# A change to a kernel

A Trainium2 kernel in raw Bass. Each change is traced through the code before it is run; then its result is given, and at the end why.

## The inputs

From the reference program:

~~~python
kernel_name = 'mk_cond_seq_d4_seqx_r4_4664d1'
~~~

The reference program's inputs, by name, type and shape:

~~~text
x: float32 [16, 256, 256]
condB_dt: float32 [16]
itok_B_0_15: int32 [16]
condB_t: float32 [16]
itok_B_34_63: int32 [16]
fside_Bx16xSxS_0: float32 [16, 16, 256, 256]
mask_Bx1xSxS_bk0: bool [16, 1, 256, 256]
L0_cond_A_grid: float32 [2, 256, 256]
L0_cond_B_grid: float32 [3, 256, 256]
L1_cond_down_W: float32 [64, 256]
L1_cond_down_b: float32 [64]
L1_cond_up_W: float32 [256, 64]
L1_cond_up_b: float32 [256]
L1_cond_expert_W: float32 [16, 64, 64]
L1_cond_expert_b: float32 [16, 64]
L1_cond_domain_emb: float32 [16, 64]
L1_cond_ln_gamma: float32 [256]
L1_cond_ln_beta: float32 [256]
L2_cond_W1: float32 [128, 512]
L2_cond_b1: float32 [512]
L2_cond_W2: float32 [512, 512]
L2_cond_b2: float32 [512]
L2_cond_Wsc: float32 [512, 256]
L2_cond_bsc: float32 [256]
L2_cond_Wsh: float32 [512, 256]
L2_cond_bsh: float32 [256]
L2_cond_gamma: float32 [256, 256]
L2_cond_beta: float32 [256, 256]
L2_cond_W_in: float32 [256, 256]
L2_cond_b_in: float32 [256]
L2_cond_W_out: float32 [256, 256]
L2_cond_b_out: float32 [256]
L3_cond_W_ada: float32 [256, 512]
L3_cond_b_ada: float32 [512]
L3_cond_Wq: float32 [256, 256]
L3_cond_bq: float32 [256]
L3_cond_Wk: float32 [256, 256]
L3_cond_bk: float32 [256]
L3_cond_Wv: float32 [256, 256]
L3_cond_bv: float32 [256]
L3_cond_Wo: float32 [256, 256]
L3_cond_bo: float32 [256]
L3_cond_W1: float32 [256, 1024]
L3_cond_b1: float32 [1024]
L3_cond_W2: float32 [1024, 256]
L3_cond_b2: float32 [256]
L3_cond_g2: float32 [256]
L3_cond_beta2: float32 [256]
~~~

## The kernel

This version passes the check below. Parts that the changes do not touch are left out, as marked.

~~~python
from contextlib import ExitStack
import numpy as np
import concourse.bass as bass
from concourse import mybir
ALU = mybir.AluOpType
ACT = mybir.ActivationFunctionType
AXX = mybir.AxisListType.X
F32 = mybir.dt.float32
BF16 = mybir.dt.bfloat16
I32 = mybir.dt.int32
U8 = mybir.dt.uint8
P = 128
B, S, D = 16, 256, 256
PAIRS = B // 2
H, DH = 16, 16
A, E = 64, 16
EROW = 32
FF = 1024
FB = FF // P
# ... lines 20 to 24 left out
VW = DH + 1
CH = 2
NCH = 2 * H // CH
RING = 4
LEAD = 1
HEADS = 2 * H
Q_PART = [0, 0, 1, 0, 2, 1]
K_PART = [0, 1, 0, 2, 0, 1]
STACK = len(Q_PART) * DH
MAGIC = 12582912.0
PI2_A = 6.28125
# ... lines 36 to 50 stand in the diff
def window(ap, offset, dims):
    first = list(ap.ap[0])
    return bass.AP(ap.tensor, ap.offset + offset, [first] + [list(d) for d in dims])
def adapter_to_attention_kernel(nc, i, out):
    with ExitStack() as keep:
        def sb(name, shape, dt=F32):
            return keep.enter_context(nc.sbuf_tensor(name, shape, dt))
        def sem(name):
            return keep.enter_context(nc.semaphore(name))
# ... lines 60 to 62 left out
        gradT = sb("gradT", [P, 2, S])
        lapT = sb("lapT", [P, 2, S])
# ... lines 65 to 70 left out
        gammaT = sb("gammaT", [P, 2, S])
        betaT = sb("betaT", [P, 2, S])
        w_in = sb("w_in", [P, 2, D])
        w_out = sb("w_out", [P, 2, D])
        wq, wk, wv, wo = (sb(n, [P, 2, D]) for n in ("wq", "wk", "wv", "wo"))
        w1 = sb("w1", [P, 2, FF])
# ... lines 77 to 89 stand in the diff
            (w_out, "L2_cond_W_out"), (wq, "L3_cond_Wq"), (wk, "L3_cond_Wk"), (wv, "L3_cond_Wv"),
            (wo, "L3_cond_Wo"), (w1, "L3_cond_W1"), (w2, "L3_cond_W2"), (gammaT, "gammaT"),
            (betaT, "betaT"),
        ]
        COLUMN_LOADS = [(b_in, "L2_cond_b_in"), (bk, "L3_cond_bk"), (g2, "L3_cond_g2"),
                        (beta2, "L3_cond_beta2"), (b1, "L3_cond_b1")]
# ... lines 96 to 102 stand in the diff
        p_a0, p_b0, p_b1, p_b2, p_u, p_w, X1, X3, x1 = (bufs[:, n] for n in range(9))
        def as_feature(t):
            return t[:, :, :].rearrange("p (c b) s -> p c (b s)", c=2)
# ... lines 106 to 109 left out
        xs = p_b2
        x2 = p_u
# ... lines 112 to 115 left out
        x3 = x1
        xn3 = p_b1
# ... lines 118 to 120 left out
        parts = [part_room[:, w * 12 * D:(w + 1) * 12 * D].rearrange("p (j n) -> p j n", j=3) for w in range(2)]
# ... lines 122 to 124 left out
        qs = sb("q_stack", [P, H * 2 * S], BF16)
        ks = sb("k_stack", [P, H * 2 * S], BF16)
        stacks = [t[0:STACK, :].rearrange("p (h n) -> p h n", h=H) for t in (qs, ks)]
        ffT = sb("ffT", [P, FB, 2 * S])
        x4T_hold = sb("x4T_hold", [P, 2, 2 * S])
        x4T = sb("x4T", [P, 2, 2 * S])
        V = sb("V", [P, 4, H, VW])
        bias = sb("bias", [P, RING, CH * 2, S])
        mask_raw = sb("mask_raw", [P, 4, S], U8)
        mask_add = sb("mask_add", [P, 4, S], BF16)
        Sn = sb("Sn", [P, 2, 2, S])
# ... lines 136 to 147 stand in the diff
        gs = sb("gs", [P, 2, 2])
        var = sb("var", [P, 4])
        rstd = sb("rstd", [P, 4])
        nmr = sb("nmr", [P, 2])
        back_stats, back_mv, back_var, back_rstd = (
# ... lines 153 to 162 stand in the diff
        prods = sem("prods")
        l0_in, l0_mm, x1_pre, x1_ok, x1_tr, x1T_ok = (
            sem(n) for n in ("l0_in", "l0_mm", "x1_pre", "x1_ok", "x1_tr", "x1T_ok"))
        down_mm, hid_ok, exp_mm, expT_ok, up_mm, res1_ok = (
            sem(n) for n in ("down_mm", "hid_ok", "exp_mm", "expT_ok", "up_mm", "res1_ok"))
        var_ok, rstd_ok = sem("var_ok"), sem("rstd_ok")
        back_var_ok, back_rstd_ok = sem("back_var_ok"), sem("back_rstd_ok")
        V_moved, held = sem("V_moved"), sem("held")
        mstat_ok, mstat_mm, mstat_read = sem("mstat_ok"), sem("mstat_mm"), sem("mstat_read")
        x2_ok, x2_tr, norm_ok, xnT_ok, affine_ok, y_ok = (
# ... lines 173 to 187 stand in the diff
        mask_in = i["mask_Bx1xSxS_bk0"].rearrange("(i b) o (c p) k -> i p (b o c) k", b=2, p=P)
        side_in = i["fside_Bx16xSxS_0"].rearrange("(i b) h (c p) k -> i p (b h c) k", b=2, p=P)
        sel_in = sel_dram.rearrange("(i b) a o -> i a b o", b=2)
        cond_in = cond[:, :, :].rearrange("p (i b) n -> p i (b n)", b=2)
        part_out = part_dram.rearrange("w j (c p) n -> w p j c n", p=P)
        part_in = part_dram.rearrange("w j (h d) n -> w j d h n", d=DH)
        def bc(ap, n):
            return window(ap, 0, [[0, n], list(ap.ap[1])])
        block = keep.enter_context(nc.Block())
        def run(eng, turn, front, back):
            front(0, None)
# ... lines 199 to 217 left out
        def _(sp):
# ... lines 219 to 224 left out
            def turn(j, first, last):
                for c in range(NCH):
                    if c == 2 and not last:
                        sp.wait_ge(x1_pre, LEAD + j + 1)
                        load_front(j + 1)
                    if c == RING and not last:
                        sp.wait_ge(x4T_ok, LEAD + j + 1)
                        sp.wait_ge(mask_ok, LEAD + j + 1)
                        load_small(j + 1)
                    if not first or c >= RING:
                        sp.wait_ge(biased, LEAD + j * (2 * HEADS) + 2 * CH * (c - RING + 1))
# ... lines 236 to 244 left out
        def _(pool):
            links = {}
            def add_mask(j, c):
# ... lines 248 to 251 left out
                nc.gpsimd.tensor_tensor(t, t, bc(m, CH), ALU.add).then_inc(masked, 1)
            def next_mask(j):
                pool.wait_ge(mask_loaded, (j + 1) * 16)
                pool.wait_ge(masked, LEAD + j * NCH)
                pool.nop(nofuse=True)
                nc.gpsimd.tensor_scalar(mask_add[:, :, :], mask_raw[:, :, :], NEG, None, ALU.mult).then_inc(mask_ok, 1)
                pool.wait_ge(mask_ok, LEAD + j + 1)
# ... lines 259 to 264 left out
            def front(j, n):
                def at(step):
                    return n is None or AT[step] == n
# ... lines 268 to 272 left out
                if at("prods"):
                    pool.wait_ge(f_loaded, (j + 1) * 16)
                    if not isinstance(j, int) or j > 0:
                        pool.wait_ge(V_ok, j)
                    for dst, grid in ((p_a0, gA0), (p_b1, gB1)):
                        nc.gpsimd.tensor_tensor(dst[:, :, :].rearrange("p (b c) y -> p b (c y)", b=2),
                                                F[:, :, :].rearrange("p (b c) y -> p b (c y)", b=2),
                                                bc(grid[:, :, :].rearrange("p c y -> p (c y)"), 2),
                                                ALU.mult).then_inc(prods, 1)
                if at("down"):
                    pool.wait_ge(x1_ok, j + 1)
# ... lines 284 to 295 stand in the diff
                    link.end()
            def back(j, n):
                def at(step):
                    return n is None or AT[step] == n
                if at("x5"):
# ... lines 301 to 307 stand in the diff
                for n in range(SLOTS):
                    if n % CH == 1 and 2 <= n // CH + 2 < NCH:
                        add_mask(j, n // CH + 2)
                    if with_back:
                        back(j - 1, n)
                    if with_front:
                        front(j + 1, n)
                if with_front:
                    next_mask(j + 1)
            nc.gpsimd.memset(V[:, :, :, DH:VW], 1.0).then_inc(ones_set, 1)
            for s in (mask_ok, masked):
                pool.sem_inc(s, LEAD)
# ... lines 320 to 322 left out
        def _(dve):
# ... lines 324 to 342 left out
            def whole_stats(link, pieces):
# ... lines 344 to 353 left out
                nc.vector.tensor_tensor(ms[:, :, 1], ms[:, :, 1], mv[:, 0:2, 1], ALU.add).then_inc(mstat_ok, 1)
            def whole_var(link, j, k):
                dve.wait_ge(mstat_mm, j * 2 + k + 1)
                nc.vector.tensor_copy(gs[:, :, :].rearrange("p b n -> p (b n)"), G[:, 0, 0:4]).then_inc(mstat_read, 1)
# ... lines 358 to 360 left out
            def whole_nmr(link, j, k):
                dve.wait_ge(rstd_ok, j * 4 + k + 2)
                link(nc.vector.tensor_tensor(nmr[:, :], gs[:, :, 0], rstd[:, 0:2], ALU.mult))
                nc.vector.tensor_scalar(nmr[:, :], nmr[:, :], -1.0, None, ALU.mult).then_inc(norm_ok, 1)
            def affine(link, t, j, k):
# ... lines 366 to 368 left out
                be = window(betaT[:, :, :], 0, [[S, 2], [0, 2], [1, S]])
                link(nc.vector.tensor_tensor(v, v, g, ALU.mult))
                nc.vector.tensor_tensor(v, v, be, ALU.add).then_inc(affine_ok, 1)
            inner, left, right = slice(1, D - 1), slice(0, D - 2), slice(2, D)
            def front(j, n):
                def at(step):
                    return n is None or AT[step] == n
                if n is None or n == 0:
                    links["f"] = Links(dve, "front", j)
                link = links["f"]
                if at("prods"):
                    dve.wait_ge(f_loaded, (j + 1) * 16)
                    if not isinstance(j, int) or j > 0:
# ... lines 382 to 387 stand in the diff
                    nc.vector.tensor_tensor(X1[:, :, inner], p_b2[:, :, right], p_b2[:, :, left], ALU.subtract)
                    link(nc.vector.tensor_tensor(X3[:, :, inner], p_u[:, :, right], p_w[:, :, left], ALU.add))
                    dve.wait_ge(prods, 2 * j + 2)
                    nc.vector.tensor_tensor(X1[:, :, inner], X1[:, :, inner], p_a0[:, :, inner], ALU.subtract)
                    nc.vector.tensor_tensor(X3[:, :, inner], X3[:, :, inner], p_b1[:, :, inner], ALU.subtract)
                if at("edges"):
                    link(nc.vector.tensor_copy(edge_f[:, :, :].rearrange("p t (e j) -> p t e j", e=2),
                                               window(F[:, :, :], 0, [[D, 4], [D - 4, 2], [1, 4]])))
                    for m, e in enumerate((edge1, edge3)):
                        ins = nc.vector.tensor_tensor(
                            edge_p[:, m, :, :].rearrange("p (b c) j -> p b (c j)", b=2),
                            edge_f[:, :, :].rearrange("p (b c) j -> p b (c j)", b=2),
                            bc(e[:, :, :].rearrange("p c j -> p (c j)"), 2), ALU.mult)
                    link(ins)
                    for m, x in enumerate((X1, X3)):
                        ins = nc.vector.tensor_reduce(window(x[:, :, :], 0, [[D, 4], [D - 1, 2]]),
                                                      edge_p[:, m, :, :].rearrange("p t (e j) -> p t e j", e=2),
                                                      AXX, ALU.add)
# ... lines 406 to 412 stand in the diff
                    link(ins)
                    dve.wait_ge(cond_loaded, (j + 1) * 16)
                    for b in range(2):
                        ins = nc.vector.scalar_tensor_tensor(
                            out=x1[:, 2 * b:2 * b + 2, :], in0=X3[:, 2 * b:2 * b + 2, :],
                            scalar=cp[:, b, C_DT:C_DT + 1], in1=F[:, 2 * b:2 * b + 2, :],
                            op0=ALU.mult, op1=ALU.add)
                    ins.then_inc(x1_pre, 1)
                if at("xs"):
                    dve.wait_ge(up_mm, j + 1)
                    dve.wait_ge(res1_ok, j + 1)
                    link(nc.vector.tensor_tensor(xs[:, :, :], Gt, res1[:, :, :], ALU.add))
                    row_stats(link, xs, stats, mv, var[:, 0:4], var_ok)
                if at("x2"):
                    dve.wait_ge(rstd_ok, j * 4 + 1)
# ... lines 428 to 437 stand in the diff
                if at("aff0"):
                    affine(link, x2T, j, 0)
                if at("z"):
                    dve.wait_ge(win_mm, j + 1)
                    for c in range(2):
# ... lines 443 to 449 stand in the diff
                if at("aff1"):
                    affine(link, zT, j, 1)
                if at("x3"):
                    dve.wait_ge(wout_mm, j + 1)
                    dve.wait_ge(x2b_ok, j + 1)
                    link(nc.vector.tensor_tensor(x3[:, :, :], Gt, x2b[:, :, :], ALU.add))
                    row_stats(link, x3, stats, mv, var[:, 0:4], var_ok)
                if at("xn3"):
                    dve.wait_ge(rstd_ok, j * 4 + 4)
                    row_norm(xn3, x3, mv, rstd).then_inc(xn3_ok, 1)
                for w in range(2):
                    if at("qk"[w]):
                        dve.wait_ge(qk_ok, 2 * j + w + 1)
# ... lines 463 to 466 left out
                        nc.vector.tensor_tensor(pt[:, 2], rest[w], pt[:, 1], ALU.subtract).then_inc(split_ok, 1)
                if at("v"):
                    dve.wait_ge(qkv_mm, 3 * j + 3)
                    nc.vector.tensor_tensor(V_next[:, :, :], Gt, bc(bv[:, :], 4), ALU.add).then_inc(V_ok, 1)
                    link.end()
            def back(j, n):
                def at(step):
                    return n is None or AT[step] == n
                if n is None or n == 0:
                    links["b"] = Links(dve, "back", j)
                link = links["b"]
                if at("x5"):
                    dve.wait_ge(wo_mm, LEAD + j + 1)
                    dve.wait_ge(stored, LEAD + 16 * j)
                    link(nc.vector.tensor_tensor(x5[:, :, :], Gt, bc(bo[:, :], 4), ALU.add))
                    row_stats(link, x5, back_stats, back_mv, back_var[:, :, 0], back_var_ok)
# ... lines 483 to 492 stand in the diff
                dve.wait_ge(masked, LEAD + j * NCH + c + 1)
                dve.wait_ge(score_mm, j * HEADS + n + 1)
                dve.wait_ge(prob_ok, LEAD + j * HEADS + max(n - 1, 0))
                dve.nop(nofuse=True)
                for q in range(2):
                    nc.vector.tensor_tensor_reduce(
# ... lines 499 to 534 stand in the diff
                        dve.wait_ge(x4T_ok, LEAD + j + 1)
                        dve.wait_ge(wo_mm, LEAD + j)
# ... lines 537 to 545 stand in the diff
        @block.scalar
        def _(act):
            def evac(dst, src, done_sem, scale=1.0, b=0.0):
                ins = nc.scalar.activation(dst, src, ACT.Identity, bias=b, scale=scale)
                if done_sem is not None:
                    ins.then_inc(done_sem, 1)
            def front(j, n):
                def at(step):
                    return n is None or AT[step] == n
                if at("x1"):
                    act.wait_ge(x1_pre, LEAD + j + 1)
                    nc.scalar.activation(x1[:, :, :], x1[:, :, :], ACT.Relu).then_inc(x1_ok, 1)
# ... lines 558 to 560 left out
                if at("down"):
                    act.wait_ge(down_mm, j + 1)
                    nc.scalar.activation(hidT, G[0:A, 0, :], ACT.Gelu, bias=down_b[:, 0:1]).then_inc(hid_ok, 1)
# ... lines 564 to 568 left out
                for k in range(2):
# ... lines 570 to 578 left out
                    if at(("aff0", "aff1")[k]):
                        act.wait_ge(affine_ok, 2 * j + k + 1)
                        src = (x2T, zT)[k]
                        for c in range(2):
                            for b in range(2):
                                ins = nc.scalar.activation(
                                    yT[:, c, b * S:(b + 1) * S], src[:, c, b * S:(b + 1) * S], ACT.Silu,
                                    bias=cp[:, b, C_SHIFT + c:C_SHIFT + c + 1],
                                    scale=cp[:, b, C_SCALE + c:C_SCALE + c + 1])
                        ins.then_inc(y_ok, 1)
                if at("x3_turn"):
                    act.wait_ge(x3_tr, j + 1)
                    if not isinstance(j, int) or j > 0:
                        act.wait_ge(held, j)
                    for c in range(2):
                        for b in range(2):
                            evac(x4T[:, c, b * S:(b + 1) * S], G[:, c, b * S:(b + 1) * S],
                                 x4T_ok if c and b else None, scale=cp[:, b, C_ONESC + c:C_ONESC + c + 1],
                                 b=cp[:, b, C_SHIFT3 + c:C_SHIFT3 + c + 1])
                for w in range(2):
                    if at("qk"[w]):
                        act.wait_ge(qkv_mm, 3 * j + w + 1)
# ... lines 601 to 618 stand in the diff
                if at("ctx"):
                    act.wait_ge(ctx_tr, LEAD + j + 1)
                    evac(ctxT[:, :, :], G[:, :, :], ctxT_ok)
                if at("hn_turn"):
                    act.wait_ge(hn_tr, j + 1)
# ... lines 624 to 636 stand in the diff
                    h = n - HEAD0
                    if 0 <= h < HEADS:
                        act.wait_ge(pt_tr, LEAD + j * HEADS + max(h - 2, 0))
                        for q in range(2):
                            act.wait_ge(biased, LEAD + j * 2 * HEADS + 2 * h + q + 1)
                            ins = nc.scalar.activation(Pr[:, h % 3, q, :], Sn[:, h % 2, q, :], ACT.Exp,
# ... lines 643 to 663 stand in the diff
        def _(pe):
            def turned(src):
                for t in range(4):
                    for c in range(2):
                        ins = pe.transpose(G[:, c, t * P:(t + 1) * P], src[:, t, c * P:(c + 1) * P], ident[:, :])
                return ins
            def by_feature(w, xT):
                for m in range(2):
                    for c in range(2):
                        ins = pe.matmul(G[:, m, :], w[:, c, m * P:(m + 1) * P], xT[:, c, :],
                                        start=(c == 0), stop=(c == 1))
                return ins
            def by_token(w, xT):
                for t in range(4):
                    for c in range(2):
                        ins = pe.matmul(Gt[:, t, :], xT[:, c, t * P:(t + 1) * P], w[:, c, :],
                                        start=(c == 0), stop=(c == 1))
                return ins
            def average(j, k):
                pe.wait_ge(mstat_ok, 2 * j + k + 1)
                pe.matmul(G[:, 0, 0:4], mean_mat[:, :], ms[:, :, :].rearrange("p b n -> p (b n)"),
                          start=True, stop=True).then_inc(mstat_mm, 1)
# ... lines 686 to 703 stand in the diff
                if at("down"):
                    pe.wait_ge(x1T_ok, j + 1)
                    for c in range(2):
                        ins = pe.matmul(G[0:A, 0, :], downT[:, c, :], x1T[:, c, :], start=(c == 0), stop=(c == 1))
                    ins.then_inc(down_mm, 1)
                if at("expert"):
                    pe.wait_ge(hid_ok, j + 1)
                    wait_alone(pe, ew_loaded, (j + 1) * 16)
                    for b in range(2):
                        ins = pe.matmul(G[0:A, 1, b * S:(b + 1) * S], ew[:, b, :], hidT[:, b * S:(b + 1) * S],
# ... lines 714 to 722 left out
                if at("x2_turn"):
                    pe.wait_ge(mstat_read, 2 * j + 1)
                    turned(x2).then_inc(x2_tr, 1)
                if at("w_in"):
                    pe.wait_ge(y_ok, 2 * j + 1)
                    by_feature(w_in, yT).then_inc(win_mm, 1)
                if at("avg1"):
                    average(j, 1)
                if at("w_out"):
                    pe.wait_ge(mstat_read, 2 * j + 2)
                    pe.wait_ge(y_ok, 2 * j + 2)
                    by_token(w_out, yT).then_inc(wout_mm, 1)
                if at("x3_turn"):
                    pe.wait_ge(xn3_ok, j + 1)
                    turned(xn3).then_inc(x3_tr, 1)
                if at("q"):
                    pe.wait_ge(x4T_ok, LEAD + j + 1)
                    by_feature(wq, x4T).then_inc(qkv_mm, 1)
                if at("k"):
                    pe.wait_ge(qk_ok, 2 * j + 1)
                    by_feature(wk, x4T).then_inc(qkv_mm, 1)
                if at("v"):
                    pe.wait_ge(qk_ok, 2 * j + 2)
                    by_token(wv, x4T).then_inc(qkv_mm, 1)
            def back(j, n):
# ... lines 748 to 754 stand in the diff
                    pe.wait_ge(ctxT_ok, j + 1)
                    pe.wait_ge(held, j + 1)
                    for t in range(4):
                        for c in range(2):
                            pe.matmul(Gt[:, t, :], ctxT[:, c, t * P:(t + 1) * P], wo[:, c, :],
                                      start=(c == 0), stop=False)
                        for c in range(2):
                            ins = pe.matmul(Gt[:, t, c * P:(c + 1) * P], x4T_hold[:, c, t * P:(t + 1) * P],
                                            ident[:, :], start=False, stop=(c == 1))
                    ins.then_inc(wo_mm, 1)
# ... lines 765 to 787 stand in the diff
                pe.wait_ge(biased, LEAD + j * 2 * HEADS + 2 * max(h - 1, 0))
                for q in range(2):
                    ins = pe.matmul(SP_[:, h % 2, q * S:(q + 1) * S],
                                    stacks[0][:, hh, b * S + q * P:b * S + (q + 1) * P],
                                    stacks[1][:, hh, b * S:(b + 1) * S], start=True, stop=True)
# ... lines 793 to 799 stand in the diff
                                           Pr[:, m % 3, q, c * P:(c + 1) * P], ident[:, :])
# ... lines 801 to 822 stand in the diff
                        turn_p(j, h - LAG_T)
                    if with_back:
                        back(j - 1, n)
                    if with_front:
                        front(j + 1, n)
                    if 0 <= h - LAG_V < HEADS:
                        times_v(j, h - LAG_V)
# ... lines 830 to 835 stand in the diff
        def sb(name, shape, dt=F32):
            return ctx.enter_context(nc.sbuf_tensor(name, shape, dt))
        def sem(name):
            return ctx.enter_context(nc.semaphore(name))
        ident, mean_mat, half_neg, cond, sel_dram = (k[n] for n in ("ident", "mean_mat", "half_neg", "cond", "sel_dram"))
        w_loaded = k["w_loaded"]
# ... lines 842 to 867 left out
        tab_zero, c_loaded, small, id_ok, enc_ok, sin_ok, se_ok = (
            sem(n) for n in ("tab_zero", "c_loaded", "small", "id_ok", "enc_ok", "sin_ok", "se_ok"))
        h1_mm, h1_ok, h2_mm, h2_ok, cond_mm, sel_mm, sel_ok, sel_stored, chain, idn, acts = (
            sem(n) for n in ("h1_mm", "h1_ok", "h2_mm", "h2_ok", "cond_mm", "sel_mm", "sel_ok", "sel_stored", "chain", "idn", "acts"))
        cond_zero = sem("cond_zero")
# ... lines 873 to 918 left out
        def _(act):
            for dst, name in k["WEIGHT_LOADS"]:
                act.dma_start(dst[:, :, :], mat(name)).then_inc(w_loaded, 16)
            for dst, name in k["COLUMN_LOADS"] + [(k["bq"], "L3_cond_bq")]:
                act.dma_start(dst[:, :], cols(name)).then_inc(w_loaded, 16)
            act.dma_start(k["upT"][:, :], i["upT"]).then_inc(w_loaded, 16)
            for dst, name in k["ROW_LOADS"]:
                act.dma_start(dst[:, :], i[name].partition_broadcast(P)).then_inc(w_loaded, 16)
            act.dma_start(k["down_b"][:, :], i["L1_cond_down_b"].rearrange("(a o) -> a o", o=1)).then_inc(w_loaded, 16)
            act.wait_ge(enc_ok, 1)
            nc.scalar.activation(sn[:, :, :], red[:, :, :], ACT.Sin).then_inc(sin_ok, 1)
            act.wait_ge(sin_ok, 1)
            nc.scalar.activation(se[:, :, :], sn[:, 1:3, :], ACT.Silu).then_inc(se_ok, 1)
            act.wait_ge(h1_mm, 1)
# ... lines 933 to 941 stand in the diff
            def link(ins):
                n[0] += 1
                ins.then_inc(chain, 1)
                dve.wait_ge(chain, n[0])
# ... lines 946 to 951 left out
            nc.vector.tensor_scalar(one_v[EROW:EROW + 1, :], ok[EROW:EROW + 1, :], -1.0, 1.0, ALU.mult,
                                    ALU.add).then_inc(id_ok, 1)
# ... lines 954 to 992 left out
            for m in range(4):
                nc.vector.tensor_scalar(h2[:, m, :], ps[1][:, m * B:(m + 1) * B], cb2[:, m:m + 1], None,
                                        ALU.add).then_inc(h2_ok, 1)
# ... lines 996 to 1054 left out
        return np.exp(np.arange(half, dtype=np.float32) * step).astype(np.float32)
# ... lines 1056 to 1088 left out
~~~

## The check

Each version is built for the chip and then run in the instruction-level simulator with its race detector on. The run must end, and the outputs must be finite and agree with the reference within bounds. A version can fail by a data race, a semaphore race, a deadlock, NaN or inf, wrong values, a read of memory that it has not written, or a refusal by the build. The simulator fills memory that was never written with NaN and refuses most reads of bytes that still belong to an earlier tile.

## Change 1, to the kernel above

~~~diff
--- before.py
+++ after.py
@@ -36,15 +36,20 @@
 PI2_B = float(np.float32(np.round((2 * np.pi - PI2_A) * 2.0**21) / 2.0**21))
 PI2_C = float(2 * np.pi - PI2_A - PI2_B)
 (C_SCALE, C_SHIFT, C_ONESC, C_SHIFT3, C_DT, C_EB) = (0, 2, 4, 6, 8, 9)
-LINKS = {"front": 32, "heads": 2, "back": 3, "pool": 4, "pool_back": 1}
+LINKS = {"front": 32, "heads": 4, "back": 3, "pool": 4, "pool_back": 1}
 LAG_T, LAG_V = 2, 3
 HEAD0 = 1
 SLOTS = HEAD0 + HEADS + LAG_V
-AT = {"ctx": 0, "wo": 1, "x5": 2, "hn": 3, "hn_turn": 4, "w1": 5, "w2a": 6, "w2b": 7, "out": 8, "hold": 9,
-      "prods": 4, "diffs": 6, "edges": 7, "l0": 9, "x1": 10, "x1_turn": 11, "down": 12, "expert": 13,
-      "up": 14, "xs": 15, "x2": 16, "avg0": 17, "var0": 18, "nmr0": 19, "x2_turn": 19, "aff0": 20,
-      "w_in": 21, "z": 22, "avg1": 23, "var1": 24, "nmr1": 25, "zn": 25, "aff1": 26, "w_out": 27,
-      "x3": 28, "xn3": 29, "x3_turn": 30, "q": 31, "k": 32, "v": 33, "parts": 33}
+AT = {"ctx": 0, "wo": 1, "x5": 2, "hn": 3, "hn_turn": 4, "hold": 9,
+      "w1": (7, 8, 10, 11, 12, 13, 14, 15), "w2": (19, 20, 21, 22, 24, 25, 30, 31), "out": (23, 32),
+      "prods": 0, "prods2": 1, "diffs": 3, "edges": 4, "l0a": 5, "l0b": 6, "x1": 7, "x1_turn": 8, "down": 9,
+      "expert": 10, "up": 11, "xs": 12, "x2": 13, "stat0": 14, "avg0": 15, "nmr0": 16, "x2_turn": 16,
+      "aff0": 17, "w_in": 18, "z": 19, "avg1": 20, "nmr1": 21, "zn": 21, "aff1": 22, "w_out": 23,
+      "x3": 24, "xn3": 25, "x3_turn": 26, "q": 27, "k": 28, "v": 29, "q_parts": 28, "k_parts": 29,
+      "stack0": 31}
+GROUP = 8
+GROUPS = HEADS // GROUP
+SIG = 1.702
 def wait_alone(eng, sem, value):
     eng.wait_ge(sem, value)
     eng.nop(nofuse=True)
@@ -77,13 +82,14 @@
         w2 = sb("w2", [P, FB, D])
         b_in, bq, bk, g2, beta2 = (sb(n, [P, 2]) for n in ("b_in", "bq", "bk", "g2", "beta2"))
         b1 = sb("b1", [P, FB])
+        b1s = sb("b1s", [P, FB])
         up_b, ln_g, ln_b, b_out, bv, bo, b2 = (
             sb(n, [P, D]) for n in ("up_b", "ln_g", "ln_b", "b_out", "bv", "bo", "b2"))
         cond = sb("cond", [P, B, NC])
         sel_dram = nc.dram_tensor("sel_dram", [B, A, A], F32, kind="Internal").ap()
         part_dram = nc.dram_tensor("part_dram", [2, 3, D, 2 * S], BF16, kind="Internal").ap()
         w_loaded = sem("w_loaded")
-        bq_scaled = sem("bq_scaled")
+        scaled = sem("scaled")
         ones_set = sem("ones_set")
         WEIGHT_LOADS = [
             (gradT, "gradT"), (lapT, "lapT"), (downT, "downT"), (w_in, "L2_cond_W_in"),
@@ -96,7 +102,7 @@
         ROW_LOADS = [(up_b, "L1_cond_up_b"), (ln_g, "L1_cond_ln_gamma"), (ln_b, "L1_cond_ln_beta"),
                      (b_out, "L2_cond_b_out"), (bv, "L3_cond_bv"), (bo, "L3_cond_bo"),
                      (b2, "L3_cond_b2")]
-        N_LOADS = len(WEIGHT_LOADS) + len(COLUMN_LOADS) + len(ROW_LOADS) + 2
+        N_LOADS = len(WEIGHT_LOADS) + len(COLUMN_LOADS) + len(ROW_LOADS) + 3
         setup(nc, i, locals())
         F = sb("F", [P, 4, D])
         bufs = sb("front", [P, 9, 4, D])
@@ -136,12 +142,13 @@
         nmax = sb("nmax", [P, HEADS, 2])
         Pr = sb("Pr", [P, 3, 2, S])
         PT = sb("PT", [P, 2, 2, S])
-        rsum = sb("rsum", [P, 2, H])
+        rsum = sb("rsum", [P, GROUPS, 2, GROUP])
+        tanh = sb("tanh", [P, 2 * S])
         ctxn = sb("ctxn", [P, 4, D])
         ctxT = sb("ctxT", [P, 2, 2 * S])
         x5 = sb("x5", [P, 4, D])
         x5b = x5
-        hn = ctxn
+        hn = ffT[:, 0:2, :].rearrange("p a (b n) -> p (a b) n", b=2)
         stats = sb("stats", [P, 4, 6])
         mv = sb("mv", [P, 4, 2])
         ms = sb("ms", [P, 2, 2])
@@ -153,10 +160,12 @@
             sb(n, [P, 4, m]) for n, m in (("back_stats", 6), ("back_mv", 2), ("back_var", 1), ("back_rstd", 1)))
         edge_f = sb("edge_f", [P, 4, 8])
         edge_p = sb("edge_p", [P, 2, 4, 8])
-        G, SP_, TP, CP = (keep.enter_context(nc.psum_tensor(n, [P, 2, 512], F32))
-                          for n in ("G", "scores_ps", "PT_ps", "ctx_ps"))
+        G, SP_, TP = (keep.enter_context(nc.psum_tensor(n, [P, 2, 512], F32))
+                      for n in ("G", "scores_ps", "PT_ps"))
+        CP, FP = (keep.enter_context(nc.psum_tensor(n, [P, 512], F32)) for n in ("ctx_ps", "ff_ps"))
+        CG = CP[:, 0:2 * GROUP * VW].rearrange("p (q h w) -> p q h w", q=2, h=GROUP)
         Gt = G[:, :, :].rearrange("p c (t n) -> p (c t) n", t=2)
-        Ct = CP[:, :, :].rearrange("p c (t n) -> p (c t) n", t=2)
+        Ft = FP[:, :].rearrange("p (t n) -> p t n", t=2)
         f_loaded, cond_loaded, ew_loaded, mask_loaded = (
             sem(n) for n in ("f_loaded", "cond_loaded", "ew_loaded", "mask_loaded"))
         bias_loaded = [sem(f"bias_loaded{n}") for n in range(RING)]
@@ -173,15 +182,16 @@
             sem(n) for n in ("x2_ok", "x2_tr", "norm_ok", "xnT_ok", "affine_ok", "y_ok"))
         win_mm, x2b_ok, wout_mm, xn3_ok, x3_tr, x4T_ok = (
             sem(n) for n in ("win_mm", "x2b_ok", "wout_mm", "xn3_ok", "x3_tr", "x4T_ok"))
-        qkv_mm, qk_ok, split_ok, part_written, stack_loaded, V_ok = (
-            sem(n) for n in ("qkv_mm", "qk_ok", "split_ok", "part_written", "stack_loaded", "V_ok"))
+        qkv_mm, qk_ok, split_ok, part_written, V_ok = (
+            sem(n) for n in ("qkv_mm", "qk_ok", "split_ok", "part_written", "V_ok"))
+        stack_loaded = [sem(f"stack_loaded{b}") for b in range(2)]
         mask_ok, masked = sem("mask_ok"), sem("masked")
-        score_mm, biased, prob_ok, pt_tr, pt_even, pt_odd, pv_mm, ctx_ok = (
-            sem(n) for n in ("score_mm", "biased", "prob_ok", "pt_tr", "pt_even", "pt_odd", "pv_mm", "ctx_ok"))
+        score_mm, biased, prob_ok, pt_tr, pt_ok, pv_mm, ctx_ok = (
+            sem(n) for n in ("score_mm", "biased", "prob_ok", "pt_tr", "pt_ok", "pv_mm", "ctx_ok"))
         ctx_tr, ctxT_ok, wo_mm, hn_ok, hn_tr, hT_ok = (
             sem(n) for n in ("ctx_tr", "ctxT_ok", "wo_mm", "hn_ok", "hn_tr", "hT_ok"))
-        x5b_ok, w1_mm, ff_ok, w2_mm, out_ok, stored = (
-            sem(n) for n in ("x5b_ok", "w1_mm", "ff_ok", "w2_mm", "out_ok", "stored"))
+        x5b_ok, w1_mm, tanh_ok, ff_ok, w2_mm, out_ok, stored = (
+            sem(n) for n in ("x5b_ok", "w1_mm", "tanh_ok", "ff_ok", "w2_mm", "out_ok", "stored"))
         done = {n: sem(f"{n}_links") for n in LINKS}
         x_in = i["x"].rearrange("(i b) (c p) y -> i p (b c) y", b=2, p=P)
         x_out = out.rearrange("(i b) (c p) y -> i p (b c) y", b=2, p=P)
@@ -284,12 +294,12 @@
                     nc.gpsimd.tensor_tensor(res1[:, :, :], x1[:, :, :], bc(up_b[:, :], 4), ALU.add).then_inc(res1_ok, 1)
                 if at("xs"):
                     inv(4, 0)
-                if at("var0"):
+                if at("avg0"):
                     inv(2, 1)
                 if at("aff0"):
                     pool.wait_ge(x2_ok, j + 1)
                     nc.gpsimd.tensor_tensor(x2b[:, :, :], x2[:, :, :], bc(b_out[:, :], 4), ALU.add).then_inc(x2b_ok, 1)
-                if at("var1"):
+                if at("avg1"):
                     inv(2, 2)
                 if at("x3"):
                     inv(4, 3)
@@ -301,7 +311,7 @@
                     link = Links(pool, "pool_back", j)
                     inv_std(link, back_var[:, :, 0], back_rstd[:, :, 0], back_var_ok, back_rstd_ok, j + 1)
                     link.end()
-                if at("w1"):
+                if at("hn_turn"):
                     pool.wait_ge(hn_ok, j + 1)
                     nc.gpsimd.tensor_tensor(x5b[:, :, :], x5[:, :, :], bc(b2[:, :], 4), ALU.add).then_inc(x5b_ok, 1)
             def turn(j, with_back, with_front):
@@ -382,6 +392,7 @@
                         dve.wait_ge(part_written, j * 32)
                     by_grid(p_b0, gB0)
                     by_grid(p_b2, gB2)
+                if at("prods2"):
                     by_grid(p_u, gU)
                     link(by_grid(p_w, gW))
                 if at("diffs"):
@@ -406,7 +417,7 @@
                     ins.then_inc(l0_in, 1)
                 if at("x1"):
                     dve.wait_ge(l0_in, j + 1)
-                    dve.wait_ge(l0_mm, j + 1)
+                    dve.wait_ge(l0_mm, 2 * j + 2)
                     for c in range(2):
                         v = X3[:, :, :].rearrange("p (b c) y -> p c b y", b=2)[:, c]
                         ins = nc.vector.tensor_tensor(v, v, G[:, c, :].rearrange("p (b y) -> p b y", b=2), ALU.add)
@@ -428,10 +439,10 @@
                     link(row_norm(xs, xs, mv, rstd))
                     link(nc.vector.tensor_tensor(x2[:, :, :], xs[:, :, :], bc(ln_g[:, :], 4), ALU.mult))
                     nc.vector.tensor_tensor(x2[:, :, :], x2[:, :, :], bc(ln_b[:, :], 4), ALU.add).then_inc(x2_ok, 1)
-                if at("avg0"):
+                if at("stat0"):
                     dve.wait_ge(x2_ok, j + 1)
                     whole_stats(link, [[x2[:, 2 * b + c, :] for c in range(2)] for b in range(2)])
-                if at("var0"):
+                if at("avg0"):
                     whole_var(link, j, 0)
                 if at("nmr0"):
                     whole_nmr(link, j, 0)
@@ -443,7 +454,7 @@
                         ins = nc.vector.tensor_scalar(zT[:, c, :], G[:, c, :], b_in[:, c:c + 1], None, ALU.add)
                     link(ins)
                     whole_stats(link, [[zT[:, c, b * S:(b + 1) * S] for c in range(2)] for b in range(2)])
-                if at("var1"):
+                if at("avg1"):
                     whole_var(link, j, 1)
                 if at("nmr1"):
                     whole_nmr(link, j, 1)
@@ -483,10 +494,18 @@
                 if at("hn"):
                     dve.wait_ge(back_rstd_ok, j + 1)
                     row_norm(hn, x5, back_mv, back_rstd[:, :, 0]).then_inc(hn_ok, 1)
-                if at("out"):
-                    dve.wait_ge(w2_mm, j + 1)
-                    dve.wait_ge(x5b_ok, j + 1)
-                    nc.vector.tensor_tensor(x5b[:, :, :], Gt, x5b[:, :, :], ALU.add).then_inc(out_ok, 1)
+                for f in range(FB):
+                    if n is None or AT["w1"][f] == n:
+                        dve.wait_ge(tanh_ok, j * FB + f + 1)
+                        nc.vector.scalar_tensor_tensor(out=ffT[:, f, :], in0=tanh[:, :], scalar=1.0,
+                                                       in1=ffT[:, f, :], op0=ALU.add, op1=ALU.mult).then_inc(ff_ok, 1)
+                for m in range(2):
+                    if n is None or AT["out"][m] == n:
+                        dve.wait_ge(w2_mm, 2 * j + m + 1)
+                        dve.wait_ge(x5b_ok, j + 1)
+                        half = x5b[:, 2 * m:2 * m + 2, :]
+                        nc.vector.tensor_tensor(half, Ft, half, ALU.add).then_inc(out_ok, 1)
+                if n is None or AT["out"][1] == n:
                     link.end()
             def bias_and_max(j, n):
                 c = n // CH
@@ -499,36 +518,30 @@
                         out=Sn[:, n % 2, q, :], in0=SP_[:, n % 2, q * S:(q + 1) * S],
                         in1=bias[:, c % RING, 2 * (n % CH) + q, :], scale=-1.0, scalar=BIG,
                         op0=ALU.add, op1=ALU.min, accum_out=nmax[:, n, q:q + 1]).then_inc(biased, 1)
-            def finish_ctx(link, j, b):
-                dve.wait_ge(pv_mm, LEAD + j * HEADS + H * (b + 1))
-                if b == 0:
+            def finish_ctx(link, j, g):
+                b, first = divmod(g * GROUP, H)
+                dve.wait_ge(pv_mm, LEAD + j * HEADS + GROUP * (g + 1))
+                if g == 0:
                     dve.wait_ge(ctx_tr, LEAD + j)
-                v = CP[:, :, 0:H * VW].rearrange("p q (h w) -> p q h w", w=VW)
-                link(nc.vector.reciprocal(rsum[:, :, :], v[:, :, :, DH]))
+                link(nc.vector.reciprocal(rsum[:, g, :, :], CG[:, :, :, DH]))
                 for q in range(2):
                     ins = nc.vector.tensor_tensor(
-                        ctxn[:, 2 * b + q, :].rearrange("p (h d) -> p h d", h=H), v[:, q, :, 0:DH],
-                        window(rsum[:, q, :], 0, [[1, H], [0, DH]]), ALU.mult)
+                        ctxn[:, 2 * b + q, first * DH:(first + GROUP) * DH].rearrange("p (h d) -> p h d", h=GROUP),
+                        CG[:, q, :, 0:DH], window(rsum[:, g, q, :], 0, [[1, GROUP], [0, DH]]), ALU.mult)
                 ins.then_inc(ctx_ok, 1)
             def turn(j, with_back, with_front):
                 link = Links(dve, "heads", j)
                 for n in range(SLOTS):
                     h = n - HEAD0
-                    if n == 0:
+                    if h >= GROUP + LAG_V and (h - LAG_V) % GROUP == 0:
+                        finish_ctx(link, j, (h - LAG_V) // GROUP - 1)
+                    if 0 <= h < HEADS:
+                        bias_and_max(j, h)
+                    if n == 1:
                         dve.wait_ge(V_ok, j + 1)
                         dve.wait_ge(pv_mm, LEAD + j * HEADS)
                         nc.vector.tensor_copy(V[:, :, :, 0:DH],
                                               V_next[:, :, :].rearrange("p t (h d) -> p t h d", h=H)).then_inc(V_moved, 1)
-                    if h == H + LAG_V:
-                        finish_ctx(link, j, 0)
-                    if 0 <= h < HEADS:
-                        bias_and_max(j, h)
-                    m = h - LAG_T
-                    if 0 <= m < HEADS and m % 2:
-                        dve.wait_ge(pt_tr, LEAD + j * HEADS + m + 1)
-                        dve.wait_ge(pv_mm, LEAD + j * HEADS + m - 1)
-                        nc.vector.tensor_copy(PT[:, m % 2, :, :].rearrange("p c q -> p (c q)"),
-                                              TP[:, m % 2, :]).then_inc(pt_odd, 1)
                     if with_back:
                         back(j - 1, n)
                     if n == AT["hold"]:
@@ -537,9 +550,9 @@
                         nc.vector.tensor_copy(x4T_hold[:, :, :], x4T[:, :, :]).then_inc(held, 1)
                     if with_front:
                         front(j + 1, n)
-                finish_ctx(link, j, 1)
+                finish_ctx(link, j, GROUPS - 1)
                 link.end()
-            for s in (x1_pre, biased, pt_odd, ctx_ok, out_ok):
+            for s in (x1_pre, biased, ctx_ok, out_ok):
                 dve.sem_inc(s, LEAD)
             dve.wait_ge(ones_set, 1)
             run(dve, turn, front, back)
@@ -601,18 +614,20 @@
                         for c in range(2):
                             evac(qkf[w][:, c, :], G[:, c, :], qk_ok if c else None,
                                  scale=(DH ** -0.5, 1.0)[w], b=(bq, bk)[w][:, c:c + 1])
-                if at("parts"):
-                    for w in range(2):
+                for w in range(2):
+                    if at(("q_parts", "k_parts")[w]):
                         act.wait_ge(split_ok, 2 * j + w + 1)
                         act.dma_start(part_out[w], parts[w][:, :, :].rearrange("p j (c n) -> p j c n", c=2)
                                       ).then_inc(part_written, 16)
                 if n is None:
-                    load_stacks(j)
-            def load_stacks(j):
+                    load_stacks(j, 0)
+                    load_stacks(j, 1)
+            def load_stacks(j, b):
                 act.wait_ge(part_written, (2 * j + 2) * 16)
                 for w in range(2):
                     for s, part in enumerate((Q_PART, K_PART)[w]):
-                        act.dma_start(stacks[w][s * DH:(s + 1) * DH, :, :], part_in[w, part]).then_inc(stack_loaded, 16)
+                        act.dma_start(stacks[w][s * DH:(s + 1) * DH, :, b * S:(b + 1) * S],
+                                      part_in[w, part][:, :, b * S:(b + 1) * S]).then_inc(stack_loaded[b], 16)
             def back(j, n):
                 def at(step):
                     return n is None or AT[step] == n
@@ -624,13 +639,16 @@
                     for c in range(2):
                         evac(ctxT[:, c, :], G[:, c, :], hT_ok if c else None, scale=g2[:, c:c + 1],
                              b=beta2[:, c:c + 1])
-                if at("w1"):
-                    for f in range(FB):
+                for f in range(FB):
+                    if n is None or AT["w1"][f] == n:
                         act.wait_ge(w1_mm, j * FB + f + 1)
-                        nc.scalar.activation(ffT[:, f, :], G[:, f % 2, :], ACT.Gelu_apprx_sigmoid,
-                                             bias=b1[:, f:f + 1]).then_inc(ff_ok, 1)
-                if at("out"):
-                    act.wait_ge(out_ok, LEAD + j + 1)
+                        if f > 0:
+                            act.wait_ge(ff_ok, j * FB + f)
+                        nc.scalar.activation(tanh[:, :], FP[:, :], ACT.Tanh, bias=b1s[:, f:f + 1], scale=SIG / 2)
+                        nc.scalar.activation(ffT[:, f, :], FP[:, :], ACT.Identity,
+                                             bias=b1[:, f:f + 1]).then_inc(tanh_ok, 1)
+                if n is None or AT["out"][1] == n:
+                    act.wait_ge(out_ok, LEAD + 2 * j + 2)
                     act.dma_start(x_out[j], x5b[:, :, :]).then_inc(stored, 16)
             def turn(j, with_back, with_front):
                 for n in range(SLOTS):
@@ -643,21 +661,24 @@
                                                        bias=nmax[:, h, q:q + 1], scale=-1.0)
                         ins.then_inc(prob_ok, 1)
                     m = h - LAG_T
-                    if 0 <= m < HEADS and m % 2 == 0:
+                    if 0 <= m < HEADS:
                         act.wait_ge(pt_tr, LEAD + j * HEADS + m + 1)
                         act.wait_ge(pv_mm, LEAD + j * HEADS + max(m - 1, 0))
                         nc.scalar.activation(PT[:, m % 2, :, :].rearrange("p c q -> p (c q)"),
-                                             TP[:, m % 2, :], ACT.Identity).then_inc(pt_even, 1)
+                                             TP[:, m % 2, :], ACT.Identity).then_inc(pt_ok, 1)
                     if with_back:
                         back(j - 1, n)
                     if with_front:
                         front(j + 1, n)
+                    if with_front and n == AT["stack0"]:
+                        act.wait_ge(score_mm, j * HEADS + H)
+                        load_stacks(j + 1, 0)
                 if with_front:
                     act.wait_ge(score_mm, (j + 1) * HEADS)
-                    load_stacks(j + 1)
-            for s in (x4T_ok, prob_ok, pt_even, stored):
+                    load_stacks(j + 1, 1)
+            for s in (x4T_ok, prob_ok, pt_ok, stored):
                 act.sem_inc(s, LEAD)
-            act.wait_ge(bq_scaled, 1)
+            act.wait_ge(scaled, 3)
             run(act, turn, front, back)
             act.wait_ge(stored, LEAD + 16 * PAIRS)
         @block.tensor
@@ -686,18 +707,18 @@
             def front(j, n):
                 def at(step):
                     return n is None or AT[step] == n
-                if at("l0"):
-                    pe.wait_ge(l0_in, j + 1)
-                    if not isinstance(j, int) or j > 1:
-                        pe.wait_ge(out_ok, LEAD + j - 1)
-                    for m in range(2):
+                for m in range(2):
+                    if at(("l0a", "l0b")[m]):
+                        pe.wait_ge(l0_in, j + 1)
+                        if not isinstance(j, int) or j > 1:
+                            pe.wait_ge(hT_ok, j - 1)
                         for s, (mat, x) in enumerate(((gradT, X1), (lapT, p_b0))):
                             v = x[:, :, :].rearrange("p (b c) y -> p c b y", b=2)
                             for c in range(2):
                                 ins = pe.matmul(G[:, m, :].rearrange("p (b y) -> p b y", b=2),
                                                 mat[:, c, m * P:(m + 1) * P], v[:, c],
                                                 start=(s == 0 and c == 0), stop=(s == 1 and c == 1))
-                    ins.then_inc(l0_mm, 1)
+                        ins.then_inc(l0_mm, 1)
                 if at("x1_turn"):
                     pe.wait_ge(x1_ok, j + 1)
                     turned(x1).then_inc(x1_tr, 1)
@@ -748,7 +769,7 @@
                 def at(step):
                     return n is None or AT[step] == n
                 if at("ctx"):
-                    pe.wait_ge(ctx_ok, LEAD + 2 * j + 2)
+                    pe.wait_ge(ctx_ok, LEAD + GROUPS * (j + 1))
                     pe.wait_ge(V_ok, PAIRS if n is None else j + 2)
                     turned(ctxn).then_inc(ctx_tr, 1)
                 if at("wo"):
@@ -765,23 +786,28 @@
                 if at("hn_turn"):
                     pe.wait_ge(hn_ok, j + 1)
                     turned(hn).then_inc(hn_tr, 1)
-                if at("w1"):
-                    pe.wait_ge(hT_ok, j + 1)
-                    for f in range(FB):
-                        if f >= 2:
-                            pe.wait_ge(ff_ok, j * FB + f - 1)
+                for f in range(FB):
+                    if n is None or AT["w1"][f] == n:
+                        pe.wait_ge(hT_ok, j + 1)
+                        if f == 0:
+                            pe.wait_ge(out_ok, LEAD + 2 * j)
+                        else:
+                            pe.wait_ge(tanh_ok, j * FB + f)
                         for c in range(2):
-                            ins = pe.matmul(G[:, f % 2, :], w1[:, c, f * P:(f + 1) * P], ctxT[:, c, :],
+                            ins = pe.matmul(FP[:, :], w1[:, c, f * P:(f + 1) * P], ctxT[:, c, :],
                                             start=(c == 0), stop=(c == 1))
                         ins.then_inc(w1_mm, 1)
-                for t in range(4):
-                    if at(("w2a", "w2b")[t // 2]):
-                        if t == 0:
+                for piece in range(8):
+                    if n is None or AT["w2"][piece] == n:
+                        t, part = divmod(piece, 2)
+                        if piece == 0:
                             pe.wait_ge(ff_ok, (j + 1) * FB)
-                        for f in range(FB):
-                            ins = pe.matmul(Gt[:, t, :], ffT[:, f, t * P:(t + 1) * P], w2[:, f, :],
+                        if piece == 4:
+                            pe.wait_ge(out_ok, LEAD + 2 * j + 1)
+                        for f in range(part * FB // 2, (part + 1) * FB // 2):
+                            ins = pe.matmul(Ft[:, t % 2, :], ffT[:, f, t * P:(t + 1) * P], w2[:, f, :],
                                             start=(f == 0), stop=(f == FB - 1))
-                        if t == 3:
+                        if piece % 4 == 3:
                             ins.then_inc(w2_mm, 1)
             def scores(j, h):
                 b, hh = divmod(h, H)
@@ -793,7 +819,7 @@
                 ins.then_inc(score_mm, 1)
             def turn_p(j, m):
                 pe.wait_ge(prob_ok, LEAD + j * HEADS + m + 1)
-                pe.wait_ge(pt_odd if m % 2 else pt_even, LEAD + j * H + m // 2)
+                pe.wait_ge(pt_ok, LEAD + j * HEADS + max(m - 1, 0))
                 for q in range(2):
                     for c in range(2):
                         ins = pe.transpose(TP[:, m % 2, c * S + q * P:c * S + (q + 1) * P],
@@ -801,22 +827,23 @@
                 ins.then_inc(pt_tr, 1)
             def times_v(j, m):
                 b, h = divmod(m, H)
-                if h == 0:
-                    pe.wait_ge(ctx_ok, LEAD + 2 * j + b)
-                    if b == 0:
-                        pe.wait_ge(V_moved, j + 1)
-                pe.wait_ge(pt_odd if m % 2 else pt_even, LEAD + j * H + m // 2 + 1)
+                g, hg = divmod(m, GROUP)
+                if hg == 0:
+                    pe.wait_ge(ctx_ok, LEAD + j * GROUPS + g)
+                if m == 0:
+                    pe.wait_ge(V_moved, j + 1)
+                pe.wait_ge(pt_ok, LEAD + j * HEADS + m + 1)
                 for q in range(2):
                     for c in range(2):
-                        ins = pe.matmul(CP[:, q, h * VW:(h + 1) * VW],
+                        ins = pe.matmul(CG[:, q, hg, :],
                                         PT[:, m % 2, c, q * P:(q + 1) * P], V[:, 2 * b + c, h, :],
                                         start=(c == 0), stop=(c == 1))
                 ins.then_inc(pv_mm, 1)
             def turn(j, with_back, with_front):
                 for n in range(SLOTS):
                     h = n - HEAD0
-                    if h == 0:
-                        pe.wait_ge(stack_loaded, (j + 1) * 16 * len(Q_PART + K_PART))
+                    if h in (0, H):
+                        pe.wait_ge(stack_loaded[h // H], (j + 1) * 16 * len(Q_PART + K_PART))
                     if 0 <= h < HEADS:
                         scores(j, h)
                     if 0 <= h - LAG_T < HEADS:
@@ -830,6 +857,7 @@
             for s in (pv_mm, pt_tr, wo_mm, ctx_tr):
                 pe.sem_inc(s, LEAD)
             pe.wait_ge(w_loaded, N_LOADS * 16)
+            pe.wait_ge(scaled, 3)
             run(pe, turn, front, back)
 def setup(nc, i, k):
     with ExitStack() as ctx:
@@ -933,9 +961,11 @@
             for m in range(4):
                 nc.scalar.activation(h1[:, m, :], ps[0][:, m * B:(m + 1) * B], ACT.Silu,
                                      bias=cb1[:, m:m + 1]).then_inc(h1_ok, 1)
-            act.wait_ge(w_loaded, (k["N_LOADS"] + 1) * 16)
-            nc.scalar.mul(k["bq"][:, :], k["bq"][:, :], DH ** -0.5).then_inc(k["bq_scaled"], 1)
-            act.wait_ge(k["bq_scaled"], 1)
+            act.wait_ge(w_loaded, k["N_LOADS"] * 16)
+            nc.scalar.mul(k["bq"][:, :], k["bq"][:, :], DH ** -0.5).then_inc(k["scaled"], 1)
+            nc.scalar.mul(k["b1s"][:, :], k["b1"][:, :], SIG / 2).then_inc(k["scaled"], 1)
+            nc.scalar.mul(k["w2"][:, :, :], k["w2"][:, :, :], 0.5).then_inc(k["scaled"], 1)
+            act.wait_ge(k["scaled"], 3)
         @block.vector
         def _(dve):
             n = [0]
~~~

### Trace

1. The hunks, in order.
- Constants: `LINKS["heads"]` 2 to 4, a new `AT` (front from slot 0, `w1`/`w2`/`out` as tuples), `GROUP = 8`, so `GROUPS = 4`, `SIG`.
- Setup names: `b1s`, `scaled` for `bq_scaled`, `N_LOADS` +3.
- Buffers: `rsum` by group, new `tanh`, `hn` moves from `ctxn` onto `ffT[:, 0:2]`.
- PSUM: `CP` shrinks to one bank, new one-bank `FP`, views `CG` and `Ft`.
- Semaphores: `stack_loaded` becomes two, `pt_even`/`pt_odd` become `pt_ok`, new `tanh_ok`.
- Pool: `inv` moves to `avg0`/`avg1`, `x5b` to `hn_turn`.
- VectorE: `prods2`, `l0_mm` count, `stat0`, feed-forward product, halved `out`, grouped `finish_ctx`, V copy at slot 1, no odd PT copies.
- ScalarE: per-part DMA, split stack loads, Tanh+Identity, all PT copies.
- TensorE: `l0a`/`l0b`, sliced `w1`/`w2`, grouped `times_v`, per-half stack wait, `scaled` wait. Setup: two more scalings.

2. Space. PSUM: `G`, `SP_`, `TP` take 2 banks each, `CP` and `FP` one each: 8 of 8. `CG` uses 2·8·17 = 272 of 512 columns. SBUF grows by 2048 (`tanh`) + 32 (`b1s`) + 128 (`rsum`) bytes per partition. Several allocations are left out, so no total can be formed.

3. Setup counts. Loads are WEIGHT + COLUMN + `bq` + `upT` + ROW + `down_b`, so lists plus 3, and `N_LOADS * 16` is the full count. Three `scaled` increments meet `act.wait_ge(scaled, 3)` and `pe.wait_ge(scaled, 3)`. TensorE thus reads `w2` only after the 0.5 scaling. Other users of `N_LOADS` in left-out lines are unseen.

4. Values of the new activation. x·sigmoid(1.702x) = 0.5·x·(1 + tanh(0.851x)). Tanh takes `scale=SIG / 2` with `b1s` = 0.851·b1, Identity takes `b1`, VectorE forms (tanh + 1)·x, and the 0.5 sits in `w2`. They agree.

5. Can `FP` or `tanh` be overwritten early? For f=0 TensorE waits `out_ok` LEAD+2j, the two halves of every earlier pair. For f=1 it waits `tanh_ok` 8j+1, raised by the Identity, the second reader; the Trainium skill states that ScalarE's queue is strict FIFO. ScalarE's next Tanh waits `ff_ok` j·8+f, so VectorE has read `tanh`. For f=0, ScalarE's earlier wait on `out_ok` covers the old `ff_ok` through `w2_mm`. Ordered both ways.

6. `w2` pieces. Pieces 0,1 (slots 19,20) do t=0 with f 0..3 and 4..7; pieces 2,3 do t=1 and raise `w2_mm`. `start` at t=1 clears the bank's bits, yet t=0 is complete by then and its data stay, as the skill's PSUM page states. Piece 4 waits `out_ok` LEAD+2j+1, the first half's read at slot 23. Piece 7 at slot 31 feeds `out[1]` at 32; SLOTS is 36. `Ft` and `half` are both [128, 2, 256], with one PSUM input.

7. `hn` on `ffT`. VectorE writes it at slot 3 after the previous `w2_mm` wait; TensorE turns it at slot 4; ScalarE evacuates after `hn_tr`, then `hT_ok` releases `w1`, whose `w1_mm` gates the first `ffT` write. No overlap remains. The rearrange merges strides 512 and 256 into one regular dimension. `ctxn`, no longer shared, is rewritten at slot 12 after `ctx_tr` LEAD+j.

8. `G` order: ctx 0, wo 1, x5 2, hn_turn 4, l0a 5. Does `l0a` hit ScalarE's `hT` read? In turn j the front is j+1, so the wait is `hT_ok` ≥ j, which back(j-1) supplies. In turn 0 there is no back, and `l0_in` follows VectorE's V read. `x1` waits `l0_mm` 2j+2, both halves. The averages: `mstat_ok` comes from slot 14 or 19, TensorE at 15 or 20, and `mstat_read` gates the next writer.

9. Grouped context. `finish_ctx` runs at h=11, 19, 27 (g=0,1,2) and after the loop (g=3). At h=11 it waits `pv_mm` LEAD+32j+8; `times_v(7)` runs in TensorE slot 11. `times_v(8)` in slot 12 waits `ctx_ok` LEAD+4j+1, raised at the top of VectorE's slot 12. No cycle arises. Four links per turn match `"heads": 4`; the ctx turn waits LEAD+4(j+1).

10. `pt_ok`. `turn_p(m)` waits LEAD+32j+m-1, so copies up to m-2 are done and `TP[m % 2]` is free. At m=0 and 1 it waits for all earlier turns. The PT copy at slot m+3 waits `pv_mm` for head m-2, issued in slot m+2; `times_v(m)` at m+4 waits m+1 copies. At m=31 these are slots 34 and 35, inside the loop.

11. Stacks. At slot 31 ScalarE waits `score_mm` 32j+16, then loads columns 0:256; heads 16..31 read only 256:512. The other half waits all 32. Each semaphore gets 12·16 per turn, and TensorE waits at h=0 and h=16. May `q_parts` at slot 28 overwrite `part_dram` under a stack read? The h=16 wait precedes scores that ScalarE's slot 28 depends on, so it is ordered. Both part DMAs must land: `(2 * j + 2) * 16`.

12. Earlier loads. `prods` at slot 0 waits for F(j+1). The load sits at c=2 of the sync loop, which needs `x1_pre` of front j and `biased` from the previous turn only. `load_small` at c=4 needs `x4T_ok` and `mask_ok` of j, also from the previous turn. Neither needs progress past VectorE's slot 0.

13. V copy at slot 1 against `prods` at slot 0. Slot 0 on VectorE writes `p_b0` and `p_b2` before `V_next` is copied; `p_u`, `p_w` follow the copy. `V_next`'s storage is left out. GpSimd's `p_a0` and `p_b1` writes wait only `V_ok`, as before. No printed line puts `V_next` on `p_b0` or `p_b2`, so no fault can be claimed. TensorE's `V_moved` wait at m=0 (slot 4) covers the move itself.

14. Weighing. Every printed count closes. The riskiest new access is `FP` shared by `w1`, ScalarE, `w2` and VectorE, closed by `pe.wait_ge(tanh_ok, j * FB + f)`, `pe.wait_ge(ff_ok, (j + 1) * FB)` and the two `out_ok` waits. What is left is the unseen `V_next` placement and the unseen SBUF total. The forecast is that it should pass.

Verdict before the run: it passes the check (chance of passing: 80 in 100).

### Result

The version passed the check.

## Why change 1 passed

A near version failed with a data race:

~~~text
PsumBankConflict: PSUM bank conflict (core 0): PE WRITE(ctx_ps) and the earlier DVE READ(ctx_ps) both use PSUM bank 6, partitions 0-31, and nothing orders them: the earlier instruction is DVE instruction #202 and engine PE is only synchronized with DVE instructions through #195.
Prior Instruction I-1057 : DVE TensorTensor out=[dt.float32@ctxn_set+256:[[1024, 128], [1, 64]]] in=[dt.float32@ctx_ps_set+68:[[512, 128], [17, 4], [1, 16]], dt.float32@rsum_set+4:[[64, 128], [1, 4], [0, 16]]] op=AluOpType.mult  update:S[ctx_ok]++1
[cut]
~~~

From that version to this one (the hunks that bear on the fault; 5 others are left out):

~~~diff
--- before.py
+++ after.py
@@ -48,5 +48,5 @@
       "x3": 24, "xn3": 25, "x3_turn": 26, "q": 27, "k": 28, "v": 29, "q_parts": 28, "k_parts": 29,
       "stack0": 31}
-GROUP = 4
+GROUP = 8
 GROUPS = HEADS // GROUP
 SIG = 1.702
@@ -164,5 +164,5 @@
                       for n in ("G", "scores_ps", "PT_ps"))
         CP, FP = (keep.enter_context(nc.psum_tensor(n, [P, 512], F32)) for n in ("ctx_ps", "ff_ps"))
-        CG = CP[:, 0:3 * 2 * GROUP * VW].rearrange("p (g q h w) -> p g q h w", g=3, q=2, h=GROUP)
+        CG = CP[:, 0:2 * GROUP * VW].rearrange("p (q h w) -> p q h w", q=2, h=GROUP)
         Gt = G[:, :, :].rearrange("p c (t n) -> p (c t) n", t=2)
         Ft = FP[:, :].rearrange("p (t n) -> p t n", t=2)
@@ -524,9 +524,9 @@
                 if g == 0:
                     dve.wait_ge(ctx_tr, LEAD + j)
-                link(nc.vector.reciprocal(rsum[:, g, :, :], CG[:, g % 3, :, :, DH]))
+                link(nc.vector.reciprocal(rsum[:, g, :, :], CG[:, :, :, DH]))
                 for q in range(2):
                     ins = nc.vector.tensor_tensor(
                         ctxn[:, 2 * b + q, first * DH:(first + GROUP) * DH].rearrange("p (h d) -> p h d", h=GROUP),
-                        CG[:, g % 3, q, :, 0:DH], window(rsum[:, g, q, :], 0, [[1, GROUP], [0, DH]]), ALU.mult)
+                        CG[:, q, :, 0:DH], window(rsum[:, g, q, :], 0, [[1, GROUP], [0, DH]]), ALU.mult)
                 ins.then_inc(ctx_ok, 1)
             def turn(j, with_back, with_front):
@@ -830,5 +830,5 @@
                 g, hg = divmod(m, GROUP)
                 if hg == 0:
-                    pe.wait_ge(ctx_ok, LEAD + j * GROUPS + max(g - 2, 0))
+                    pe.wait_ge(ctx_ok, LEAD + j * GROUPS + g)
                 if m == 0:
                     pe.wait_ge(V_moved, j + 1)
@@ -836,5 +836,5 @@
                 for q in range(2):
                     for c in range(2):
-                        ins = pe.matmul(CG[:, g % 3, q, hg, :],
+                        ins = pe.matmul(CG[:, q, hg, :],
                                         PT[:, m % 2, c, q * P:(q + 1) * P], V[:, 2 * b + c, h, :],
                                         start=(c == 0), stop=(c == 1))
~~~

The near version broke in the context accumulators, and this version orders them: `CG` for every group lies in the one bank of `CP`, TensorE writes it in `times_v`, and VectorE reads it in `finish_ctx`. The first head of group g waits `pe.wait_ge(ctx_ok, LEAD + j * GROUPS + g)`, and `ctx_ok` rises on the last multiply of each group. So group 1 (head 8) starts only after group 0's reads are finished; the chain holds for every group and turn.

The near version kept three regions, `g=3`, in the same bank and waited only for `max(g - 2, 0)` groups. By this wait groups 1 and 2 therefore waited for no read of their own turn. Its message fits: the prior read starts at `ctx_ps_set+68`, which is q=1 of group 0 (4·17 = 68), and updates `ctx_ok`. PE was synchronized with DVE only through #195, while the read is #202. The write is not printed; it is likely one of group 1.

Separate columns do not help. The rule, in the message and in the Trainium skill's PSUM page, goes by bank and 32-partition quadrant, not by address. Larger groups reuse one region with a full wait.

The trace in hindsight. Step 9 decided it: "`times_v(8)` in slot 12 waits `ctx_ok` LEAD+4j+1" is the line that keeps the context bank safe. The step used it to rule out a cycle and did not test the bank conflict; step 14 named `FP` as the riskiest access, while the near run failed in `ctx_ps`.

Step 13 is false in "wait only `V_ok`": those GpSimd writes also follow `pool.wait_ge(f_loaded, (j + 1) * 16)`.

Steps 2 and 13 rested on left-out lines. The pass settles their doubts for the simulator: the allocations fit, and the unseen `V_next` placement gives no race or wrong value there. Chip behaviour was not run.

To carry over. When a change packs several accumulation groups into one PSUM bank and quadrant, and another engine reads an earlier group before a later one is written, check that the later group's first matmul is ordered after that read, even where the columns differ.
